# A change to a kernel

A Trainium2 kernel in raw Bass. Each change is traced through the code before it is run; then its result is given, and at the end why.

## The inputs

From the reference program:

~~~python
kernel_name = 'mk_prb_d1_jaxref_r8_2b400a'
_drawn_inputs = setup_inputs
def setup_inputs(seed: int=0):
    np.random.seed(seed)
    _w = jnp.asarray
    def _L0_attn_setup():
        import jax, jax.numpy as jnp
        import numpy as np
        B, S, D, H, F = (4, 1024, 128, 16, 64)
        DK = D // H
        EPS = 1e-06
        def _heads(x, W, b):
            y = jnp.einsum('bsd,de->bse', x, W) + b
            return y.reshape(x.shape[0], x.shape[1], H, DK).transpose(0, 2, 1, 3)
        key = jax.random.key(seed)
        ks = jax.random.split(key, 6)
        scale = 1.0 / np.sqrt(D)
        x = jax.random.normal(ks[0], (B, S, D), dtype=jnp.float32)
        Wq = jax.random.normal(ks[1], (D, D), dtype=jnp.float32) * scale
        Wk = jax.random.normal(ks[2], (D, D), dtype=jnp.float32) * scale
        Wv = jax.random.normal(ks[3], (D, D), dtype=jnp.float32) * scale
        Wo = jax.random.normal(ks[4], (D, D), dtype=jnp.float32) * scale
        rw = jax.random.normal(ks[5], (H, DK, F), dtype=jnp.float32) / np.sqrt(DK)
        zb = jnp.zeros((D,), dtype=jnp.float32)
        return {'x': x, 'Wq': Wq, 'bq': zb, 'Wk': Wk, 'bk': zb, 'Wv': Wv, 'bv': zb, 'Wo': Wo, 'bo': zb, 'rw': rw}
    _L0_attn_in = _L0_attn_setup()
    def _L0_ffn_setup():
        import jax, jax.numpy as jnp
        import numpy as np
        E, H, I = (8, 128, 512)
        B, S = (4, 256)
        key = jax.random.key(seed)
        k0, k1, k2, k3 = jax.random.split(key, 4)
        s = 0.02
        return {'hidden_states': jax.random.normal(k0, (B, S, H), dtype=jnp.float32), 'w1': jax.random.normal(k1, (E, H, I), dtype=jnp.float32) * s, 'b1': jnp.zeros((E, I), dtype=jnp.float32), 'w2': jax.random.normal(k2, (E, I, H), dtype=jnp.float32) * s, 'b2': jnp.zeros((E, H), dtype=jnp.float32), 'wr': jax.random.normal(k3, (H, E), dtype=jnp.float32) * s, 'br': jnp.zeros((E,), dtype=jnp.float32)}
    _L0_ffn_in = _L0_ffn_setup()
    _d = {'L0_attn_x': _L0_attn_in['x'], 'L0_attn_Wq': _L0_attn_in['Wq'], 'L0_attn_bq': _L0_attn_in['bq'], 'L0_attn_Wk': _L0_attn_in['Wk'], 'L0_attn_bk': _L0_attn_in['bk'], 'L0_attn_Wv': _L0_attn_in['Wv'], 'L0_attn_bv': _L0_attn_in['bv'], 'L0_attn_Wo': _L0_attn_in['Wo'], 'L0_attn_bo': _L0_attn_in['bo'], 'L0_attn_rw': _L0_attn_in['rw'], 'L0_ffn_w1': _L0_ffn_in['w1'], 'L0_ffn_b1': _L0_ffn_in['b1'], 'L0_ffn_w2': _L0_ffn_in['w2'], 'L0_ffn_b2': _L0_ffn_in['b2'], 'L0_ffn_wr': _L0_ffn_in['wr'], 'L0_ffn_br': _L0_ffn_in['br']}
    _x0 = _d['L0_attn_x']
    _d['L0_attn_x'] = jax.random.normal(jax.random.fold_in(jax.random.key(seed), 1), (16, 256, 128), dtype=_x0.dtype)
    del _x0
    return _d
def setup_inputs(seed=0):
    import zlib
    import numpy as np
    out = dict(_drawn_inputs(seed))
    spreads = {'L0_attn_bq': (0.0, 0.8),
     'L0_attn_bk': (0.0, 0.8),
     'L0_attn_bv': (0.0, 0.1),
     'L0_attn_bo': (0.0, 0.1),
     'L0_ffn_b1': (0.0, 0.636),
     'L0_ffn_b2': (0.0, 0.1),
     'L0_ffn_br': (0.0, 0.1)}
    factors = {}
    for name, (base, spread) in spreads.items():
        noise = np.random.default_rng([zlib.crc32(name.encode()), seed]).standard_normal(out[name].shape)
        drawn = base * np.exp(spread * noise) if base else spread * noise
        out[name] = jnp.asarray(drawn.astype(out[name].dtype))
    for name, factor in factors.items():
        out[name] = (out[name] * factor).astype(out[name].dtype)
    return out
~~~

## The kernel

This version passes the check below. Parts that the changes do not touch are left out, as marked.

~~~python
from contextlib import ExitStack
import concourse.bass as bass
from concourse import mybir
F32 = mybir.dt.float32
F32R = mybir.dt.float32r
BF16 = mybir.dt.bfloat16
I32 = mybir.dt.int32
ALU = mybir.AluOpType
ACT = mybir.ActivationFunctionType
AX = mybir.AxisListType
P = 128
D = 128
NBATCH, S = 16, 256
K = S // P
TILES = NBATCH * K
ROWS = NBATCH * S
H, DK, F = 16, 8, 64
G = 4
GH = H // G
GD = GH * DK
NC = H * F // P
HD = D // NC
TB = 2 * HD
E, I = 8, 512
IB = I // P
SLOTS = TILES + E - 1
XW = D + 2
CB = 2
CT = CB * K
CN = CB * S
CHUNKS = NBATCH // CB
VW = D + E
RT = 8
AHEAD = 16
PARTS = [(0, 2), (2, 8), (8, AHEAD)]
FIRST_MOVES = 4
KF_MOVES = {i: 1 for i in range(FIRST_MOVES, 14)} | {14: 2}
QF_MOVES = {i: 2 for i in range(FIRST_MOVES, 14)}
# ... lines 39 to 50 stand in the diff
def build(nc, x, Wq, bq, Wk, bk, Wv, bv, Wo, bo, rw, w1, b1, w2, b2, wr, br, out):
    ctx = ExitStack()
    with ctx:
        def sb(name, shape, dt):
            return ctx.enter_context(nc.sbuf_tensor(name, shape, dt))
        def sem(name):
            return ctx.enter_context(nc.semaphore(name))
        def strided(ap, dims):
            return bass.AP(ap.tensor, ap.offset, [list(ap.ap[0])] + [list(d) for d in dims])
        sorted_x = nc.dram_tensor("sorted_x", [SLOTS * P, XW], F32, kind="Internal").ap()
        w1x = nc.dram_tensor("w1x", [E * P, WX], F32, kind="Internal").ap()
        ident = sb("ident", [P, P], F32)
        before = sb("before", [P, P], BF16)
# ... lines 64 to 68 left out
        wo_sb = sb("wo_sb", [P, D], F32)
# ... lines 70 to 77 left out
        ln_eps = sb("ln_eps", [P, 1], F32)
        bias_vro = sb("bias_vro", [P, VW + D], F32)
        bias_v, bias_r, bias_o = bias_vro[:, 0:D], bias_vro[:, D:VW], bias_vro[:, VW:VW + D]
        b2_all = sb("b2_all", [P, E * D], F32)
        b1_in = sb("b1_in", [E * IB, P], F32)
        b1_T = sb("b1_T", [P, E * IB], F32)
        w2_sb = sb("w2_sb", [P, E * IB * D], F32)
        x_all = sb("x_all", [P, NBATCH, K * D], F32)
        rows_all = sb("rows_all", [P, TILES, XW], F32)
        xnT = [sb(f"xnT{n}", [P, CN], F32) for n in range(2)]
        q_all = sb("q_all", [P, NBATCH * S], F32)
        k_all = sb("k_all", [P, NBATCH * S], F32)
        v_all = sb("v_all", [P, TILES, VW], F32)
        logits = v_all[:, :, D:VW]
        v_ones = [sb(f"v_ones{n}", [P, K, NC, 2 * HD], F32) for n in range(2)]
# ... lines 93 to 97 left out
        q_feat = [sb(f"q_feat{n}", [P, NC, S], F32) for n in range(2)]
# ... lines 99 to 101 left out
        ka = [sb(f"ka{n}", [P, S], F32) for n in range(2)]
        pk = [sb(f"pk{n}", [P, S // TB, 2, TB], F32) for n in range(2)]
        pk_tok = sb("pk_tok", [P, 2 * S // TB, TB], F32)
        inv_den = sb("inv_den", [P, 2 * S // TB, 2], F32)
        attn_tok = sb("attn_tok", [P, S], F32)
        attn_T = [sb(f"attn_T{n}", [P, S], F32) for n in range(2)]
        warm = sb("warm", [P, 1], F32)
# ... lines 109 to 126 left out
        slot_no_i = sb("slot_no_i", [P, SLOTS], I32)
        slot_no = sb("slot_no", [P, SLOTS], F32)
        passed = sb("passed", [P, SLOTS, E], F32)
        expert_f = sb("expert_f", [P, SLOTS], F32)
        expert_no = sb("expert_no", [P, SLOTS], I32)
# ... lines 132 to 138 left out
        w1_slot = [sb(f"w1_slot{u}", [P, WX], F32) for u in range(W1_RING)]
# ... lines 140 to 143 left out
        feat = [ctx.enter_context(nc.psum_tensor(f"feat{n}", [P, 1024], F32)) for n in range(2)]
        kv_ps_t = ctx.enter_context(nc.psum_tensor("kv_bank", [P, 512], F32))
        kt_ps_t = ctx.enter_context(nc.psum_tensor("kt_bank", [P, 512], F32))
        o_ps_t = ctx.enter_context(nc.psum_tensor("o_bank", [P, 512], F32))
        w_ps_t = ctx.enter_context(nc.psum_tensor("w_bank", [P, 512], F32))
        xnT_bank = [kv_ps_t[:, :], kt_ps_t[:, :]]
        q_bank = [feat[n][:, 0:CN] for n in range(2)]
        k_bank = [feat[n][:, CN:2 * CN] for n in range(2)]
        v_bank = [t[:, 0:K * VW].rearrange("p (k n) -> p k n", k=K) for t in (o_ps_t, w_ps_t)]
        rank_bank = w_ps_t[:, 0:E * TILES].rearrange("p (e t) -> p e t", e=E)
# ... lines 154 to 159 stand in the diff
        y_bank = [o_ps_t[:, 0:D], kt_ps_t[:, 0:D]]
        zeroed = sem("zeroed")
        ones_made = sem("ones_made")
        eps_ready = sem("eps_ready")
        consts_ready = sem("consts_ready")
        rank_ready = sem("rank_ready")
        mask_ready = sem("mask_ready")
        bits_ready = sem("bits_ready")
        pool_step = sem("pool_step")
        x_in = [sem(f"x_in{c}") for c in range(CHUNKS)]
        wts_in, wo_in, rw_in = sem("wts_in"), sem("wo_in"), sem("rw_in")
        vro_in, b2_in = sem("vro_in"), sem("b2_in")
        b1_loaded, b1_ready, w1x_in = sem("b1_loaded"), sem("b1_ready"), sem("w1x_in")
        w2_in, filled = sem("w2_in"), sem("filled")
        stats_ready, mv_ready, std_ready, rstd_ready = sem("stats_ready"), sem("mv_ready"), sem("std_ready"), sem("rstd_ready")
        xn_ready, xn_dve = sem("xn_ready"), sem("xn_dve")
# ... lines 176 to 187 left out
        kv_ready, bias_ready, ka_ready, pk_ready = sem("kv_ready"), sem("bias_ready"), sem("ka_ready"), sem("pk_ready")
        pk_turned, inv_ready, tok_scaled, tok_ready = sem("pk_turned"), sem("inv_ready"), sem("tok_scaled"), sem("tok_ready")
# ... lines 190 to 192 left out
        w1_in = [sem(f"w1_in{u}") for u in range(W1_RING)]
# ... lines 194 to 201 left out
        def due(eng, s, n):
            if n > 0:
                eng.wait_ge(s, n)
# ... lines 205 to 207 left out
                    if lo <= j < hi:
                        eng.wait_ge(x_part_in[n], 16)
            else:
                eng.wait_ge(slot_in[j % SLOT_RING], 16 * (j // SLOT_RING))
        block = ctx.enter_context(nc.Block(no_gpsimd_drain=True))
        @block.sync
        def _(sp):
# ... lines 215 to 220 stand in the diff
            load_x(1)
            sp.dma_start(wvr_sb[:, 0:D], Wv).then_inc(wts_in, 16)
            sp.dma_start(wvr_sb[:, D:VW], wr).then_inc(wts_in, 16)
            sp.dma_start(bq_col[:, :], bq.rearrange("(p a) -> p a", a=1)).then_inc(wts_in, 16)
            sp.dma_start(bk_col[:, :], bk.rearrange("(p a) -> p a", a=1)).then_inc(wts_in, 16)
            load_x(2)
            for c in range(3, CHUNKS):
                load_x(c)
# ... lines 229 to 234 stand in the diff
            sp.dma_start(w1x[:, 0:I], w1.rearrange("e p n -> (e p) n")).then_inc(w1x_in, 16)
            sp.dma_start(w2_sb[:, :].rearrange("p (e a d) -> p e a d", e=E, a=IB),
                         w2.rearrange("e (a p) d -> p e a d", p=P)).then_inc(w2_in, 16)
            sp.wait_ge(b1_ready, 1)
            sp.dma_start(w1x[:, I:WX].rearrange("(e p) a -> p e a", p=P),
                         b1_T[:, :].rearrange("p (e a) -> p e a", a=IB)).then_inc(w1x_in, 16)
            w1_reg = [sp.alloc_register(f"w1_of{n}") for n in range(2)]
            def load_w1(j):
                sp.reg_load(w1_reg[j % 2], expert_no[0:1, j:j + 1])
                e = sp.snap(w1_reg[j % 2], min_val=0, max_val=E - 1)
                due(sp, hid_ps, j - W1_RING + 1)
                due(sp, hid_ready, IB * (j - W1_RING + 1))
                sp.dma_start(w1_slot[j % W1_RING][:, :], w1x[bass.ds(e * P, P), :]).then_inc(w1_in[j % W1_RING], 16)
            def store_res(b):
                sp.wait_ge(r_ready, b + 1)
                sp.dma_start(out_b[b], res[b % R_RING][:, :]).then_inc(r_stored[b % R_RING], 16)
            def load_x_part(n):
                lo, hi = PARTS[n]
                sp.dma_start(slots_all[:, lo:hi, :], sorted_x[lo * P:hi * P, :].rearrange("(j p) w -> p j w", p=P)) \
                    .then_inc(x_part_in[n], 16)
            def load_slot(j):
                u = j % SLOT_RING
                sp.wait_ge(y_out[(j - SLOT_RING) % Y_RING], 16 * ((j - SLOT_RING) // Y_RING + 1))
                sp.dma_start(slot_rows[u][:, :], sorted_x[j * P:(j + 1) * P, :]).then_inc(slot_in[u], 16)
            for b in range(NBATCH - 6):
                store_res(b)
            sp.wait_ge(w1x_in, 32)
            sp.wait_ge(placed, 3)
            for j in range(W1_RING):
                load_w1(j)
            sp.wait_ge(x_moved, 16 * TILES)
            load_x_part(0)
            load_x_part(1)
            store_res(NBATCH - 6)
# ... lines 269 to 278 stand in the diff
        @block.gpsimd
        def _(pool):
            steps = [0]
            def then(ins):
                steps[0] += 1
                ins.then_inc(pool_step, 1)
                pool.wait_ge(pool_step, steps[0])
            pool.memset(ln_eps[:, :], LN_EPS).then_inc(eps_ready, 1)
            then(pool.memset(ident[:, :], 0.0))
            pool.affine_select(out=ident[:, :], in_=ident[:, :], compare_op=ALU.not_equal, fill=1.0, base=0,
                               pattern=[[-1, P]], channel_multiplier=1).then_inc(consts_ready, 1)
            pool.memset(ones_b[:, :], 1.0).then_inc(consts_ready, 1)
            pool.iota(row_i[:, :], [[0, 1]], base=0, channel_multiplier=1).then_inc(mask_ready, 1)
            def normalise(c):
                pool.wait_ge(rstd_ready, c + 1)
                for t in range(c * CT, c * CT + NORM[c]):
# ... lines 295 to 301 stand in the diff
                normalise(c)
            pool.memset(ones_f[:, :], 1.0).then_inc(ones_made, 1)
            for c in range(4, CHUNKS):
                normalise(c)
            then(pool.memset(before[:, :], 1.0))
            pool.affine_select(out=before[:, :], in_=before[:, :], compare_op=ALU.is_gt, fill=0.0, base=0,
                               pattern=[[1, P]], channel_multiplier=-1).then_inc(mask_ready, 1)
# ... lines 309 to 314 left out
            then(pool.iota(slot_no_i[:, :], [[1, SLOTS]], base=0, channel_multiplier=0))
            pool.tensor_copy(slot_no[:, :], slot_no_i[:, :]).then_inc(mask_ready, 1)
            pool.iota(rows_all[:, :, D + 1:XW].bitcast(I32), [[K * P, NBATCH], [1, K]], base=0, channel_multiplier=K) \
                .then_inc(mask_ready, 1)
            def out_bias(b):
                pool.wait_ge(kv_ready, 2 * (b + 1))
                due(pool, pk_ready, 2 * (b - 1))
                pool.tensor_scalar(o_bias[b % 2][:, :], kv_sum[b % 2][:, :], EPS, den_eps[:, 0:1], ALU.mult, ALU.add) \
                    .then_inc(bias_ready, 1)
            def spread_v(b):
                pool.wait_ge(v_saved, b + 1)
                due(pool, kv_ps, b - 1)
                pool.tensor_tensor(v_ones[b % 2][:, :, :, 0:HD],
                                   v_all[:, K * b:K * (b + 1), 0:D].rearrange("p k (c d) -> p k c d", d=HD),
                                   strided(bias_v, [(0, K), (HD, NC), (1, HD)]), ALU.add).then_inc(v_spread, 1)
            def add_out_bias(b):
                pool.tensor_tensor(x_all[:, b, :], x_all[:, b, :], strided(bias_o, [(0, K), (1, D)]), ALU.add).then_inc(x_biased, 1)
            def move(t):
                pool.indirect_dma_start(sorted_x, bass.IndirectOffsetOnAxis(ap=place_i[:, t:t + 1], axis=0),
                                        rows_all[:, t, :], None).then_inc(x_moved, 16)
            pool.wait_ge(vro_in, 16 * 3)
            spread_v(0)
            pool.wait_ge(xn_dve, CHUNKS)
# ... lines 338 to 343 left out
            for i in range(NBATCH):
# ... lines 345 to 350 left out
                if i + 1 < NBATCH:
# ... lines 352 to 356 left out
                if i < FIRST_MOVES:
                    for b in range(NBATCH // FIRST_MOVES * i, NBATCH // FIRST_MOVES * (i + 1)):
                        add_out_bias(b)
            out_bias(NBATCH - 1)
            def put(j):
                pool.wait_ge(y_ready, j + 1)
                pool.indirect_dma_start(out_rows, bass.IndirectOffsetOnAxis(ap=slot_rows[j % SLOT_RING][:, D + 1:XW].bitcast(I32), axis=0),
                                        y_sb[j % Y_RING], None, bounds_check=ROWS - 1, oob_is_err=False,
                                        compute_op=ALU.add) \
                    .then_inc(y_out[j % Y_RING], 16)
            for u in range(R_RING):
                pool.wait_ge(r_stored[u], 16 * NBATCH // R_RING)
            for j in range(SLOTS):
                put(j)
            for u in range(Y_RING):
                pool.wait_ge(y_out[u], 16 * ((SLOTS - 1 - u) // Y_RING + 1))
# ... lines 373 to 390 stand in the diff
                        n = K * h + k
# ... lines 392 to 404 stand in the diff
                due(pe, q_dve, b)
                for k in range(K):
                    for g in range(G):
                        r = slice(GD * g, GD * (g + 1))
                        at = (g % 2) * 512 + k * GH * F
                        ins = pe.matmul(feat[g // 2][:, at:at + GH * F], k_all[r, b * S + k * P:b * S + (k + 1) * P],
                                        rw_bd[r, :], start=True, stop=True)
                ins.then_inc(kf_ps, 1)
            def q_features(b):
                pe.wait_ge(k_act, b + 1)
                pe.wait_ge(k_dve, b + 1)
                for half in range(2):
                    for g in range(G):
                        r = slice(GD * g, GD * (g + 1))
                        at = (g % 2) * 512 + half * S
                        ins = pe.matmul(feat[g // 2][:, at:at + S], rw_bd[r, half * P:(half + 1) * P],
                                        q_all[r, b * S:(b + 1) * S], start=True, stop=True)
                ins.then_inc(qf_ps, 1)
            def key_values(b):
                s = b % 2
                due(pe, kv_ready, 2 * b)
                pe.wait_ge(v_spread, b + 1)
                for par in range(2):
                    for k in range(K):
                        for j in range(G):
                            ins = pe.matmul(kv_bank[GD * j:GD * (j + 1), par, :], v_ones[s][:, k, 2 * j + par, :],
                                            k_feat[s][:, j * 2 * K + k * 2 + par, :], start=(k == 0), stop=(k == K - 1))
                ins.then_inc(kv_ps, 1)
            def turn(i):
                due(pe, ka_ready, i - 1)
                pe.wait_ge(kv_ready, 2 * i)
                for par in range(2):
                    ins = pe.transpose(kt_bank[:, par * P:(par + 1) * P], kv_T[(i - 1) % 2][:, par, :], ident[:, :])
                ins.then_inc(turn_ps, 1)
            def outputs(b):
                s = b % 2
# ... lines 441 to 450 stand in the diff
            def out_project(b):
                pe.wait_ge(tok_ready, b + 1)
                due(pe, r_ready, b)
                for k in range(K):
                    ins = pe.matmul(wo_bank[:, k * D:(k + 1) * D], attn_T[b % 2][:, k * P:(k + 1) * P], wo_sb[:, :],
                                    start=True, stop=True)
                ins.then_inc(wo_ps, 1)
            pe.wait_ge(rw_in, 16 * H)
            pe.wait_ge(qk_saved, 2 * CHUNKS)
            for i in range(NBATCH):
                k_features(i)
                if i == 1:
                    pe.wait_ge(spread, 2)
                    pe.wait_ge(mask_ready, 9)
                    pe.wait_ge(v_saved, 2 * CHUNKS)
                    pe.matmul(rank_bank, before[:, :], onehot[:, :, :], start=True, stop=False)
                    pe.matmul(rank_bank, ones_b[:, :], earlier[:, :, :], start=False, stop=True)
                    pe.matmul(count_bank, ones_b[:, :], strided(upto[:, 0, TILES - 1:TILES], [(TILES, E)]),
                              start=True, stop=True).then_inc(counted, 1)
                    pe.wait_ge(b1_loaded, 16)
# ... lines 471 to 484 stand in the diff
                pe.reg_load(expert_reg[j % REGS], expert_no[0:1, j:j + 1])
            def expert_in(j):
                return pe.snap(expert_reg[j % REGS], min_val=0, max_val=E - 1)
            def turn_slot(j):
                rows_in(pe, j)
                due(pe, xsT_ready, j - 1)
                pe.transpose(xsT_bank[j % 2], slot_rows[j % SLOT_RING][:, 0:D], ident[:, :]).then_inc(xsT_ps, 1)
            def up(j):
                bank = hid_bank[j % HID]
                pe.wait_ge(w1_in[j % W1_RING], 16 * (j // W1_RING + 1))
                pe.wait_ge(xsT_ready, j + 1)
                due(pe, hid_ready, IB * (j - HID + 1))
                for a in range(IB):
                    ins = pe.matmul(bank[:, a * P:(a + 1) * P], w1_slot[j % W1_RING][:, a * P:(a + 1) * P], xsT[j % X_RING][:, :],
                                    start=True, stop=True)
                ins.then_inc(hid_ps, 1)
            def down(j):
                u, bank = j % H_RING, y_bank[j % 2]
                e = expert_in(j)
                pe.wait_ge(hid_ready, IB * (j + 1))
                due(pe, y_ready, j - 1)
                for a in range(IB):
                    ins = pe.matmul(bank, hidden_T[u][:, a * P:(a + 1) * P], w2_sb[:, bass.ds(e * IB * D + a * D, D)],
                                    start=(a == 0), stop=(a == IB - 1))
                ins.then_inc(y_ps, 1)
            pe.wait_ge(placed, 3)
# ... lines 511 to 527 stand in the diff
            turn_slot(4)
            pe.wait_ge(pk_ready, 2 * NBATCH)
            down(0)
            read_expert(1)
            for j in range(3, SLOTS):
                up(j)
                read_expert(j - 1)
                if j + 2 < SLOTS:
                    turn_slot(j + 2)
                down(j - 2)
            read_expert(SLOTS - 1)
            down(SLOTS - 2)
            down(SLOTS - 1)
        @block.scalar
# ... lines 542 to 549 stand in the diff
                act.activation(std[:, t], meanvar[:, t, 1], ACT.Sqrt, bias=ln_eps[:, 0:1]).then_inc(std_ready, 1)
            def save_xnT(c):
                act.wait_ge(xnT_ps, c + 1)
                due(act, v_ps, 2 * c - 2)
                act.activation(xnT[c % 2][:, :], xnT_bank[c % 2], ACT.Copy).then_inc(xnT_ready, 1)
            def save_qk(c, n):
                bank, bias, dst = ((q_bank, bq_col, q_all), (k_bank, bk_col, k_all))[n]
                act.wait_ge(qk_ps, 2 * c + n + 1)
                act.activation(dst[:, c * CN:(c + 1) * CN], bank[c % 2], ACT.Identity, bias=bias[:, 0:1]).then_inc(qk_saved, 1)
            def save_v(c, h):
                act.wait_ge(v_ps, 2 * c + h + 1)
                at = K * (CB * c + h)
# ... lines 562 to 588 stand in the diff
                due(act, kv_ps, b - 1)
                act.activation(k_feat[s][:, 0:2 * GH, 0:P], feat[0][:, :].rearrange("p (c n) -> p c n", n=P), ACT.Relu) \
                    .then_inc(k_act, 1)
            def q_relu(b):
# ... lines 593 to 607 stand in the diff
                due(act, o_ps, i - 2)
                act.activation(ka[i % 2][:, :], kt_bank[:, 0:S], ACT.Copy).then_inc(ka_ready, 1)
            act.wait_ge(mask_ready, 9)
            for i in range(NBATCH):
                k_relu(i)
                if i == 1:
                    act.wait_ge(gate_in, 1)
# ... lines 615 to 623 stand in the diff
                for a in range(IB):
# ... lines 625 to 632 stand in the diff
            gelu(2)
            for j in range(3, SLOTS):
                gelu(j)
        @block.vector
        def _(dve):
            dve.memset(rw_bd[:, :], 0.0).then_inc(zeroed, 1)
            def row_stats(c):
                dve.wait_ge(x_in[c], 16)
                for t in range(c * CT, (c + 1) * CT):
                    ins = dve.bn_stats(stats[:, t, :], x_all[:, t // K, (t % K) * D:(t % K + 1) * D])
                ins.then_inc(stats_ready, 1)
                dve.wait_ge(stats_ready, c + 1)
                for t in range(c * CT, (c + 1) * CT):
                    ins = dve.bn_aggr(meanvar[:, t, :], stats[:, t, :])
                ins.then_inc(mv_ready, 1)
            def row_scale(c):
                dve.wait_ge(std_ready, c + 1)
                t = slice(c * CT, (c + 1) * CT)
                dve.reciprocal(rstd[:, t], std[:, t]).then_inc(rstd_ready, 1)
            steps = [0]
            def then(ins):
                steps[0] += 1
                ins.then_inc(route, 1)
                dve.wait_ge(route, steps[0])
            def find_top(n):
                dve.wait_ge(v_saved, (n + 1) * RT // K)
                if n == 0:
                    dve.wait_ge(vro_in, 16 * 3)
                then(dve.tensor_tensor(logits[:, n * RT:(n + 1) * RT, :], logits[:, n * RT:(n + 1) * RT, :],
                                       strided(bias_r, [(0, RT), (1, E)]), ALU.add))
                for t in range(n * RT, (n + 1) * RT):
                    ins = dve.max(top8[:, t, :], logits[:, t, :])
                steps[0] += 1
                ins.then_inc(route, 1)
# ... lines 667 to 677 left out
            def normalise(c):
                dve.wait_ge(rstd_ready, c + 1)
                for t in range(c * CT + NORM[c], (c + 1) * CT):
                    ins = dve.tensor_scalar(rows_all[:, t, 0:D], x_all[:, t // K, (t % K) * D:(t % K + 1) * D],
                                            meanvar[:, t, 0:1], rstd[:, t:t + 1], ALU.subtract, ALU.mult)
                ins.then_inc(xn_dve, 1)
            dve.wait_ge(mask_ready, 1)
            then(dve.tensor_scalar(bit_i[:, 0:1], row_i[:, :], 3, 1, ALU.arith_shift_right, ALU.bitwise_and))
            then(dve.tensor_scalar(bit_i[:, 1:2], row_i[:, :], 4, 1, ALU.arith_shift_right, ALU.bitwise_and))
            then(dve.tensor_copy(bit_f[:, :], bit_i[:, :]))
# ... lines 688 to 702 stand in the diff
                        pick(c // 2)
            def scan_rows():
                flat = lambda m: m[:, :, :].rearrange("p e t -> p (e t)")
                then(dve.tensor_tensor_scan(flat(upto), flat(keep), flat(onehot), 0.0, ALU.mult, ALU.add))
            def list_earlier():
                dve.tensor_tensor(earlier[:, :, :], upto[:, :, :], onehot[:, :, :], ALU.subtract).then_inc(spread, 2)
                dve.tensor_tensor(gate_d[:, :], top8[:, :, 1], top8[:, :, 0], ALU.subtract).then_inc(gate_in, 1)
# ... lines 710 to 729 left out
            def compare_slots():
                dve.tensor_tensor(passed[:, :, :], strided(slot_no[:, 0:1], [(1, SLOTS), (0, E)]),
                                  strided(tiles_upto[:, 0:1], [(0, SLOTS), (1, E)]), ALU.is_ge).then_inc(slots_compared, 1)
# ... lines 733 to 736 left out
            def k_relu(b):
                s = b % 2
                dve.wait_ge(kf_ps, b + 1)
                due(dve, kv_ps, b - 1)
                dve.tensor_scalar(k_feat[s][:, 2 * GH:4 * GH, 0:P], feat[1][:, :].rearrange("p (c n) -> p c n", n=P),
                                  0.0, None, ALU.max).then_inc(k_dve, 1)
            def q_relu(b):
# ... lines 744 to 750 stand in the diff
                dve.wait_ge(x_biased, b + 1)
# ... lines 752 to 771 stand in the diff
                due(dve, turn_ps, b - 1)
                due(dve, bias_ready, b - 1)
                for par in range(2):
                    dve.scalar_tensor_tensor(out=kv_T[s][:, par, :], in0=kv_bank[:, par, 0:P],
                                             scalar=kv_bank[:, par, P:P + 1], in1=head_mask[:, :],
                                             op0=ALU.add, op1=ALU.mult,
                                             accum_out=kv_sum[s][:, par:par + 1]).then_inc(kv_ready, 1)
# ... lines 779 to 808 stand in the diff
                dve.tensor_copy(xsT[j % X_RING][:, :], xsT_bank[j % 2]).then_inc(xsT_ready, 1)
            b2_reg = [dve.alloc_register(f"b2_of{n}") for n in range(2)]
            def gate_b2(j):
                dve.reg_load(b2_reg[j % 2], expert_no[0:1, j:j + 1])
                e = dve.snap(b2_reg[j % 2], min_val=0, max_val=E - 1)
                rows_in(dve, j)
                dve.tensor_scalar(gated_b2[j % 2][:, :], b2_all[:, bass.ds(e * D, D)], slot_rows[j % SLOT_RING][:, D:D + 1], None,
                                  ALU.mult).then_inc(b2_gated, 1)
            def finish_y(j):
                dve.wait_ge(y_ps, j + 1)
                dve.wait_ge(b2_gated, j + 1)
                due(dve, y_out[j % Y_RING], 16 * (j // Y_RING))
                dve.scalar_tensor_tensor(out=y_sb[j % Y_RING], in0=y_bank[j % 2],
                                         scalar=slot_rows[j % SLOT_RING][:, D:D + 1], in1=gated_b2[j % 2][:, :],
# ... lines 823 to 835 stand in the diff
            finish_y(0)
            for j in range(3, SLOTS):
                if j + 2 < SLOTS:
                    save_xsT(j + 2)
                gate_b2(j - 2)
                finish_y(j - 2)
            for j in range(SLOTS - 2, SLOTS):
                gate_b2(j)
                finish_y(j)
_NAMES = ["x", "Wq", "bq", "Wk", "bk", "Wv", "bv", "Wo", "bo", "rw", "w1", "b1", "w2", "b2", "wr", "br"]
def kernel(L0_attn_x, L0_attn_Wq, L0_attn_bq, L0_attn_Wk, L0_attn_bk, L0_attn_Wv, L0_attn_bv, L0_attn_Wo, L0_attn_bo,
# ... lines 847 to 858 left out
    out = nc.dram_tensor("out", [NBATCH, S, D], F32, kind="ExternalOutput").ap()
# ... lines 860 to 862 left out
~~~

## The check

Each version is built for the chip and then run in the instruction-level simulator with its race detector on. The run must end, and the outputs must be finite and agree with the reference within bounds. A version can fail by a data race, a semaphore race, a deadlock, NaN or inf, wrong values, a read of memory that it has not written, or a refusal by the build. The simulator fills memory that was never written with NaN and refuses most reads of bytes that still belong to an earlier tile.

## Change 1, to the kernel above

~~~diff
--- before.py
+++ after.py
@@ -39,12 +39,12 @@
 SLOT_RING = AHEAD
 Y_RING = 16
 R_RING = 4
-W1_RING = 4
+W1_RING = 6
 X_RING = 4
 H_RING = 4
 HID = 3
 REGS = 3
-NORM = [2] + [3] * (CHUNKS - 1)
+NORM = [0, 2, 2] + [3] * (CHUNKS - 3)
 WX = I + IB
 LN_EPS = 1e-5
 EPS = 1e-6
@@ -154,6 +154,7 @@
         count_bank = w_ps_t[:, E * TILES:E * TILES + E]
         kv_bank = kv_ps_t[:, 0:2 * (P + 1)].rearrange("p (a n) -> p a n", a=2)
         o_bank, kt_bank, wo_bank = o_ps_t[:, :], kt_ps_t[:, :], w_ps_t[:, 0:K * D]
+        last_bank = feat[0][:, 512:1024]
         b1_bank = w_ps_t[:, 512 - E * IB:512]
         hid_bank = [feat[0][:, 0:I], feat[0][:, I:2 * I], feat[1][:, 0:I]]
         xsT_bank = [feat[1][:, I:I + P], kv_ps_t[:, 0:P]]
@@ -215,6 +216,8 @@
             def load_x(c):
                 sp.dma_start(x_all[:, CB * c:CB * (c + 1), :],
                              x_b[CB * c:CB * (c + 1)].rearrange("b p n -> p b n")).then_inc(x_in[c], 16)
+            def every_row(v):
+                return bass.AP(v.tensor, v.offset, [[0, P]] + [list(d) for d in v.ap])
             load_x(0)
             sp.dma_start(wq_sb[:, :], Wq).then_inc(wts_in, 16)
             sp.dma_start(wk_sb[:, :], Wk).then_inc(wts_in, 16)
@@ -229,6 +232,12 @@
             sp.wait_ge(zeroed, 1)
             for h in range(H):
                 sp.dma_start(rw_bd[h * DK:(h + 1) * DK, (h % GH) * F:(h % GH + 1) * F], rw[h]).then_inc(rw_in, 16)
+            sp.dma_start(bias_v, every_row(bv)).then_inc(vro_in, 16)
+            sp.dma_start(bias_r, every_row(br)).then_inc(vro_in, 16)
+            sp.dma_start(bias_o, every_row(bo)).then_inc(vro_in, 16)
+            sp.dma_start(b1_in[:, :], b1.rearrange("e (a n) -> (e a) n", n=P)).then_inc(b1_loaded, 16)
+            sp.dma_start(b2_all[:, :], every_row(b2.rearrange("e d -> (e d)"))).then_inc(b2_in, 16)
+            sp.dma_start(wo_sb[:, :], Wo).then_inc(wo_in, 16)
             sp.wait_ge(ones_made, 1)
             sp.dma_start(sorted_x.rearrange("(j p) w -> p j w", p=P),
                          strided(ones_f[:, :], [(0, SLOTS), (1, XW)])).then_inc(filled, 16)
@@ -269,10 +278,8 @@
             load_x_part(2)
             for b in range(NBATCH - 5, NBATCH - 1):
                 store_res(b)
-            load_w1(W1_RING)
-            load_w1(W1_RING + 1)
             store_res(NBATCH - 1)
-            for j in range(W1_RING + 2, SLOTS):
+            for j in range(W1_RING, SLOTS):
                 load_w1(j)
                 if j + 2 >= AHEAD and j + 2 < SLOTS:
                     load_slot(j + 2)
@@ -295,7 +302,6 @@
                     ins = pool.tensor_scalar(rows_all[:, t, 0:D], x_all[:, t // K, (t % K) * D:(t % K + 1) * D],
                                              meanvar[:, t, 0:1], rstd[:, t:t + 1], ALU.subtract, ALU.mult)
                 ins.then_inc(xn_ready, 1)
-            normalise(0)
             then(pool.iota(rank_i[:, :, :], [[0, RT], [-1, E]], base=E, channel_multiplier=0))
             pool.tensor_copy(rank_w[:, :, :], rank_i[:, :, :]).then_inc(rank_ready, 1)
             for c in range(1, 4):
@@ -373,18 +379,20 @@
         @block.tensor
         def _(pe):
             def turn_rows(c):
-                pe.wait_ge(xn_ready, c + 1)
+                due(pe, xn_ready, c)
                 pe.wait_ge(xn_dve, c + 1)
                 due(pe, xnT_ready, c - 1)
                 for n in range(CT):
                     ins = pe.transpose(xnT_bank[c % 2][:, n * P:(n + 1) * P], rows_all[:, c * CT + n, 0:D], ident[:, :])
                 ins.then_inc(xnT_ps, 1)
-            def project(c):
+            def project_qk(c):
                 s = c % 2
                 pe.wait_ge(xnT_ready, c + 1)
                 due(pe, qk_saved, 2 * c - 2)
                 pe.matmul(q_bank[s], wq_sb[:, :], xnT[s][:, :], start=True, stop=True).then_inc(qk_ps, 1)
                 pe.matmul(k_bank[s], wk_sb[:, :], xnT[s][:, :], start=True, stop=True).then_inc(qk_ps, 1)
+            def project_v(c):
+                s = c % 2
                 for h in range(CB):
                     due(pe, v_saved, 2 * c - 1 + h)
                     for k in range(K):
@@ -392,13 +400,22 @@
                         ins = pe.matmul(v_bank[h][:, k, :], xnT[s][:, n * P:(n + 1) * P], wvr_sb[:, :],
                                         start=True, stop=True)
                     ins.then_inc(v_ps, 1)
+            def keep_warm(n):
+                for t in range(n):
+                    pe.transpose(xnT_bank[1][:, (t % CT) * P:(t % CT + 1) * P], ident[:, :], ident[:, :])
             pe.wait_ge(consts_ready, 2)
+            keep_warm(20)
             turn_rows(0)
+            keep_warm(4)
             pe.wait_ge(wts_in, 16 * 6)
             for c in range(CHUNKS):
+                if c == 0:
+                    project_qk(c)
                 if c + 1 < CHUNKS:
                     turn_rows(c + 1)
-                project(c)
+                if c > 0:
+                    project_qk(c)
+                project_v(c)
             def k_features(b):
                 s = b % 2
                 due(pe, q_act, b)
@@ -441,10 +458,12 @@
                 pe.wait_ge(ka_ready, b + 1)
                 pe.wait_ge(q_act, b + 1)
                 pe.wait_ge(q_dve, b + 1)
-                due(pe, pk_ready, 2 * b)
+                if b < NBATCH - 1:
+                    due(pe, pk_ready, 2 * b)
+                bank = o_bank if b < NBATCH - 1 else last_bank
                 for par in range(2):
                     for j in range(G):
-                        ins = pe.matmul(o_bank[GD * j:GD * (j + 1), par * S:(par + 1) * S],
+                        ins = pe.matmul(bank[GD * j:GD * (j + 1), par * S:(par + 1) * S],
                                         ka[(b + 1) % 2][:, par * P + GD * j:par * P + GD * (j + 1)],
                                         q_feat[s][:, 2 * j + par, :], start=True, stop=True)
                 ins.then_inc(o_ps, 1)
@@ -471,14 +490,14 @@
                     pe.transpose(b1_bank, b1_in[:, :], ident[0:E * IB, 0:E * IB]).then_inc(counted, 1)
                 if i >= 2:
                     outputs(i - 2)
+                if i >= 1:
+                    turn(i)
+                q_features(i)
                 if i == 3:
                     pe.wait_ge(placed, 1)
                     pe.wait_ge(wo_in, 16)
                 if i >= 3:
                     out_project(i - 3)
-                q_features(i)
-                if i >= 1:
-                    turn(i)
                 key_values(i)
             expert_reg = [pe.alloc_register(f"expert{n}") for n in range(REGS)]
             def read_expert(j):
@@ -511,17 +530,17 @@
             pe.wait_ge(w2_in, 16)
             pe.wait_ge(q_act, NBATCH)
             pe.wait_ge(q_dve, NBATCH)
-            turn_slot(0)
             outputs(14)
             turn(16)
+            out_project(13)
+            turn_slot(0)
+            outputs(15)
             turn_slot(1)
-            out_project(13)
-            outputs(15)
             up(0)
             out_project(14)
+            out_project(15)
             turn_slot(2)
             up(1)
-            out_project(15)
             turn_slot(3)
             up(2)
             read_expert(0)
@@ -542,8 +561,6 @@
         def _(act):
             act.wait_ge(eps_ready, 1)
             act.activation(warm[:, :], ln_eps[:, :], ACT.Sqrt)
-            def every_row(v):
-                return bass.AP(v.tensor, v.offset, [[0, P]] + [list(d) for d in v.ap])
             def deviation(c):
                 act.wait_ge(mv_ready, c + 1)
                 t = slice(c * CT, (c + 1) * CT)
@@ -562,27 +579,25 @@
                 act.activation(v_all[:, at:at + K, :], v_bank[h], ACT.Copy) \
                     .then_inc(v_saved, 1)
             deviation(0)
+            save_xnT(0)
             deviation(1)
-            act.dma_start(bias_v, every_row(bv)).then_inc(vro_in, 16)
-            act.dma_start(bias_r, every_row(br)).then_inc(vro_in, 16)
-            act.dma_start(bias_o, every_row(bo)).then_inc(vro_in, 16)
-            act.dma_start(b1_in[:, :], b1.rearrange("e (a n) -> (e a) n", n=P)).then_inc(b1_loaded, 16)
-            act.dma_start(b2_all[:, :], every_row(b2.rearrange("e d -> (e d)"))).then_inc(b2_in, 16)
-            act.dma_start(wo_sb[:, :], Wo).then_inc(wo_in, 16)
             deviation(2)
             act.wait_ge(wts_in, 16 * 6)
-            save_xnT(0)
             for c in range(CHUNKS):
+                if c == 0:
+                    save_qk(c, 0)
                 if c + 1 < CHUNKS:
                     save_xnT(c + 1)
-                save_qk(c, 0)
+                if c > 0:
+                    save_qk(c, 0)
                 save_qk(c, 1)
-                if c == CHUNKS - 3:
-                    act.activation(warm[:, :], ln_eps[:, :], ACT.Exp)
+                if c == 0:
+                    deviation(3)
                 for h in range(CB):
                     save_v(c, h)
-                if c + 3 < CHUNKS:
-                    deviation(c + 3)
+                if c + 4 < CHUNKS:
+                    deviation(c + 4)
+            act.activation(warm[:, :], ln_eps[:, :], ACT.Exp)
             def k_relu(b):
                 s = b % 2
                 act.wait_ge(kf_ps, b + 1)
@@ -593,15 +608,17 @@
                 s = b % 2
                 act.wait_ge(qf_ps, b + 1)
                 due(act, o_ps, b - 1)
-                act.activation(q_feat[s][:, 0:NC // 2, :].rearrange("p c n -> p (c n)"), feat[0][:, :], ACT.Relu) \
+                act.activation(q_feat[s][:, 0:NC // 2, :].rearrange("p c n -> p (c n)"), feat[0][:, :], ACT.Relu)
+                act.activation(q_feat[s][:, NC // 2:3 * NC // 4, :].rearrange("p c n -> p (c n)"), feat[1][:, 0:512], ACT.Relu) \
                     .then_inc(q_act, 1)
             def save_outputs(b):
                 s = b % 2
                 act.wait_ge(o_ps, b + 1)
                 act.wait_ge(bias_ready, b + 1)
                 due(act, pk_turned, b - 1)
+                bank = o_bank if b < NBATCH - 1 else last_bank
                 for par in range(2):
-                    act.activation(pk[s][:, :, par, :], o_bank[:, par * S:(par + 1) * S].rearrange("p (t r) -> p t r", r=TB), ACT.Identity,
+                    act.activation(pk[s][:, :, par, :], bank[:, par * S:(par + 1) * S].rearrange("p (t r) -> p t r", r=TB), ACT.Identity,
                                    bias=o_bias[s][:, par:par + 1]).then_inc(pk_ready, 1)
             def save_turned(i):
                 act.wait_ge(turn_ps, i)
@@ -615,9 +632,9 @@
                     act.activation(gate_e[:, :], gate_d[:, :], ACT.Exp).then_inc(gate_exp, 1)
                 if i >= 2:
                     save_outputs(i - 2)
-                q_relu(i)
                 if i >= 1:
                     save_turned(i)
+                q_relu(i)
             def gelu(j):
                 act.wait_ge(hid_ps, j + 1)
                 due(act, y_ps, j - H_RING + 1)
@@ -625,8 +642,8 @@
                     act.activation(hidden_T[j % H_RING][:, a * P:(a + 1) * P], hid_bank[j % HID][:, a * P:(a + 1) * P], ACT.Gelu,
                                    bias=w1_slot[j % W1_RING][:, I + a:I + a + 1]).then_inc(hid_ready, 1)
             act.activation(warm[:, :], ln_eps[:, :], ACT.Gelu)
+            save_turned(16)
             save_outputs(14)
-            save_turned(16)
             save_outputs(15)
             gelu(0)
             gelu(1)
@@ -688,15 +705,15 @@
             then(dve.tensor_copy(head_mask[:, F:P], strided(bit_f[:, 0:1], [(0, F)])))
             then(dve.tensor_scalar(head_mask[:, 0:F], head_mask[:, F:P], -1.0, 1.0, ALU.mult, ALU.add))
             dve.tensor_scalar(den_eps[:, :], bit_f[:, 1:2], EPS, None, ALU.mult).then_inc(bits_ready, 1)
-            for c in range(3):
+            for c in range(4):
                 row_stats(c)
                 row_scale(c)
                 normalise(c)
             for c in range(CHUNKS):
-                if c + 3 < CHUNKS:
-                    row_stats(c + 3)
-                    row_scale(c + 3)
-                    normalise(c + 3)
+                if c + 4 < CHUNKS:
+                    row_stats(c + 4)
+                    row_scale(c + 4)
+                    normalise(c + 4)
                 if c % 2 == 1:
                     find_top(c // 2)
                     if c + 1 < CHUNKS:
@@ -744,7 +761,7 @@
                 s = b % 2
                 dve.wait_ge(qf_ps, b + 1)
                 due(dve, o_ps, b - 1)
-                dve.tensor_scalar(q_feat[s][:, NC // 2:NC, :].rearrange("p c n -> p (c n)"), feat[1][:, :],
+                dve.tensor_scalar(q_feat[s][:, 3 * NC // 4:NC, :].rearrange("p c n -> p (c n)"), feat[1][:, 512:1024],
                                   0.0, None, ALU.max).then_inc(q_dve, 1)
             def residual(b):
                 dve.wait_ge(wo_ps, b + 1)
@@ -752,20 +769,20 @@
                 due(dve, r_stored[b % R_RING], 16 * (b // R_RING))
                 dve.tensor_tensor(res[b % R_RING][:, :].rearrange("p (k d) -> p k d", k=K), wo_bank.rearrange("p (k d) -> p k d", k=K),
                                   x_all[:, b, :].rearrange("p (k d) -> p k d", k=K), ALU.add).then_inc(r_ready, 1)
-            def token_rows(b):
-                s = b % 2
+            def turn_tokens(b):
                 dve.wait_ge(pk_ready, 2 * (b + 1))
                 dve.transpose(pk_tok[:, :, :].rearrange("p n r -> p (n r)"),
-                              pk[s][:, :, :, :].rearrange("p t a r -> p (t a r)")).then_inc(pk_turned, 1)
+                              pk[b % 2][:, :, :, :].rearrange("p t a r -> p (t a r)")).then_inc(pk_turned, 1)
                 dve.wait_ge(pk_turned, b + 1)
                 dve.reciprocal(inv_den[:, :, :], strided(pk_tok[:, 0, HD:HD + 1], [(TB, 2 * S // TB), (DK, 2)])).then_inc(inv_ready, 1)
+            def scale_tokens(b):
                 dve.wait_ge(inv_ready, b + 1)
                 dve.tensor_tensor(strided(attn_tok[:, 0:1], [(HD, 2 * S // TB), (DK, 2), (1, DK)]),
                                   strided(pk_tok[:, 0, 0:1], [(TB, 2 * S // TB), (DK, 2), (1, DK)]),
                                   strided(inv_den[:, 0, 0:1], [(2, 2 * S // TB), (1, 2), (0, DK)]), ALU.mult).then_inc(tok_scaled, 1)
                 dve.wait_ge(tok_scaled, b + 1)
                 due(dve, wo_ps, b - 1)
-                dve.transpose(attn_T[s][:, :], attn_tok[:, :]).then_inc(tok_ready, 1)
+                dve.transpose(attn_T[b % 2][:, :], attn_tok[:, :]).then_inc(tok_ready, 1)
             def mask_kv(b):
                 s = b % 2
                 dve.wait_ge(kv_ps, b + 1)
@@ -779,30 +796,30 @@
             dve.wait_ge(mask_ready, 9)
             for i in range(NBATCH):
                 k_relu(i)
-                if i >= 1:
-                    mask_kv(i - 1)
+                if i >= 2:
+                    turn_tokens(i - 2)
                 if i == 0:
                     pick(CHUNKS // 2 - 1)
                     scan_rows()
                 q_relu(i)
                 if i == 0:
                     list_earlier()
+                if i >= 2:
+                    scale_tokens(i - 2)
+                if i >= 4:
+                    residual(i - 4)
+                mask_kv(i)
                 if i == 1:
                     count_slots()
                     find_first()
-                if i >= 2:
-                    token_rows(i - 2)
                 if i == 2:
                     place_rows()
-                if i >= 3:
-                    residual(i - 3)
                 if i == 3:
                     place_gates()
                 if i == 4:
                     compare_slots()
                 if i == 5:
                     name_experts()
-            mask_kv(NBATCH - 1)
             def save_xsT(j):
                 dve.wait_ge(xsT_ps, j + 1)
                 due(dve, hid_ps, j - X_RING + 1)
@@ -823,13 +840,16 @@
                                          op0=ALU.mult, op1=ALU.add).then_inc(y_ready, 1)
             dve.wait_ge(b2_in, 16)
             save_xsT(0)
+            residual(12)
+            turn_tokens(14)
+            scale_tokens(14)
+            residual(13)
+            turn_tokens(15)
+            scale_tokens(15)
+            residual(14)
+            residual(15)
             save_xsT(1)
-            token_rows(14)
-            residual(13)
-            token_rows(15)
-            residual(14)
             save_xsT(2)
-            residual(15)
             save_xsT(3)
             save_xsT(4)
             gate_b2(0)
~~~

### Trace

1. Hunks in order.
 - Constants: `W1_RING` goes from 4 to 6, and `NORM = [0, 2, 2] + [3] * 5`.
 - `last_bank = feat[0][:, 512:1024]` is a new name for a PSUM bank.
 - SP gains `every_row` and six loads (`vro_in`, `b1_loaded`, `b2_in`, `wo_in`) that ACT used to issue.
 - SP tail: `load_w1` calls are regrouped.
 - Pool: `normalise(0)` is removed.
 - PE front: `due(pe, xn_ready, c)`, `project` split in two, and `keep_warm` into the kt bank.
 - PE `outputs`: batch 15 goes to `last_bank`.
 - PE loop: `turn(i)` and `q_features(i)` precede `out_project(i - 3)`.
 - PE tail: `out_project`, `turn_slot` and `outputs` are reordered.
 - ACT: the order of deviations and saves changes, `q_relu` gains half of `feat[1]`, and `save_turned` comes before `q_relu`.
 - DVE: a prologue of four chunks, a half-size `q_relu`, `token_rows` split, `mask_kv(i)` at the end of a trip, `residual(i - 4)`, and a new tail order.

2. `NORM` has 1+2+5 = 8 entries for `CHUNKS` = 8. With `NORM[0]` = 0, DVE normalises tiles 0..3 of chunk 0 and Pool does none. Pool raises `xn_ready` for chunks 1..7, so its values are 1..7. `due(pe, xn_ready, c)` asks for nothing at c=0, 1 at c=1 and 7 at c=7, and all are met. Pool lines 338 to 343 are left out; whether one of them counts `xn_ready` cannot be seen.

3. Can the front hang?
 - `deviation(0)` lets DVE reach `normalise(0)`, `xn_dve` = 1, and `turn_rows(0)` runs. `save_xnT(0)` follows, then `deviation(1)` and `deviation(2)`.
 - `project_qk(0)` needs `xnT_ready` 1, which is present. `save_xnT(1)` needs `turn_rows(1)`, hence `xn_dve` 2 and `xn_ready` 1, both available after `deviation(1)`.
 - `deviation(3)` needs `mv_ready` 4, which DVE gives after `normalise(2)`.
 - Middle trip c=3: DVE's `find_top(1)` waits for `v_saved` 8, and ACT's `save_v(3, 1)` gives that without needing anything later from DVE.
 The front runs through.

4. Does `keep_warm` touch a bank in use? It writes `xnT_bank[1]`, the kt bank, 512 columns, before `turn_rows(1)` on the same queue. The Trainium skill's PSUM page says matmuls complete in program order. ACT reads only the kv bank in that span. `ident` is covered by `consts_ready` 2.

5. Are the split projections still guarded? `xnT[c % 2]` is overwritten under `due(act, v_ps, 2 * c - 2)`, which is `project_v(c-2)` finished, after its q and k matmuls. `q_bank[s]` and `k_bank[s]` are guarded by `qk_saved` 2c-2. Both hold at c=2 (values 2 and 2).

6. `q_relu`: ACT now reads `feat[0]` and `feat[1][:, 0:512]`; DVE reads `feat[1][:, 512:1024]`. Each half of `feat[1]` is a full 2 KiB bank, so the engines do not share one. Columns 0:4, 4:6 and 6:8 of `q_feat` cover `NC` = 8. `q_act` sits on the second activation, and ACT is strict FIFO by the PSUM page, so the count covers both. `k_features` waits for `q_act` and `q_dve`.

7. The loop, trip i=8.
 - PE `outputs(6)` needs `ka_ready` 7, given in trip 7.
 - `turn(8)` needs `kv_ready` 16, which is `mask_kv(7)` at the end of DVE's trip 7.
 - `out_project(5)` needs `tok_ready` 6 (`scale_tokens(5)`, DVE trip 7) and `r_ready` 5 (`residual(4)`, DVE trip 8). `residual(4)` needs `wo_ps` 5, from `out_project(4)` in PE trip 7, and precedes `mask_kv(8)` on DVE. `mask_kv(8)` waits for `key_values(8)`, which follows `out_project(5)`.
 There is no cycle here. The last trip, i=15, likewise runs `out_project(12)` with `r_ready` 12 from `residual(11)`. The loop leaves `r_ready` = 12, since `residual(i - 4)` reaches only 11.

8. The split of `token_rows`: `pk_tok` is written by `turn_tokens(b)` after DVE has waited for `tok_scaled` b in `scale_tokens(b - 1)`. `inv_ready` is waited for at the start of `scale_tokens(b)`. Both orders hold.

9. `last_bank` is also `hid_bank[1]`. Could `up(1)` overwrite it before `save_outputs(15)` reads it? `up(1)` follows `out_project(15)`, which waits for `tok_ready` 16, hence `turn_tokens(15)` and `pk_ready` 32. That wait closes the overwrite. `outputs(15)` itself writes after `q_act` 16, so ACT's last read of `feat[0]` is done.

10. The tail waits, with the counts from step 7. PE runs `outputs(14)`, `turn(16)`, `out_project(13)`, `turn_slot(0)`.
 - `outputs(14)`: `pk_ready` 28 comes from `save_outputs(13)` in ACT's trip 15. Met.
 - `turn(16)`: `kv_ready` 32 and `ka_ready` 15. Met.
 - `out_project(13)`: `tok_ready` 14 is met by `scale_tokens(13)` in DVE's trip 15. Then `due(pe, r_ready, b)` with b=13 asks for `r_ready` ≥ 13.

11. Who raises `r_ready` to 13? Only `residual` carries `.then_inc(r_ready, 1)` among the printed lines, and `store_res(b)` counting `b + 1` agrees with one increment per batch. So `residual(12)` is needed. It is now in the DVE tail: `dve.wait_ge(b2_in, 16)`, `save_xsT(0)`, `residual(12)`.

12. Can `save_xsT(0)` finish first? It begins with `dve.wait_ge(xsT_ps, j + 1)`, that is `xsT_ps` ≥ 1. The increment on `xsT_ps` is in `turn_slot`, and the first call, `turn_slot(0)`, now stands after `out_project(13)` on PE. PE waits in `out_project(13)` for DVE's `residual(12)`, while DVE waits in `save_xsT(0)` for PE's `turn_slot(0)`. Each wait sits on an in-order queue ahead of the instruction that would release the other. In the code before the change, `residual(12)` ran in loop trip 15 and `turn_slot(0)` preceded `out_project(13)`, so neither half of the cycle existed.

13. Remaining places. SP loads w1 slots 0..5 without a ring wait. Slot 6 waits for `hid_ps` 1 and `hid_ready` 4, matching a ring of 6. `load_slot(j + 2)` still starts at slot 16. Two more w1 slots add 2 × 516 × 4 = 4128 bytes per partition; the total cannot be formed from the printed lines. ACT's `save_turned(16)` before `save_outputs(14)` needs only `turn_ps` 16 and `o_ps` 14, which PE has issued.

14. Weighing: the data guards traced hold, but the PE and DVE tails wait on each other on every schedule. No timing avoids the cycle, because `r_ready` stays at 12 and `xsT_ps` at 0. A build refusal over space is possible but has no printed support. The forecast is a deadlock at `out_project(13)` against `save_xsT(0)`.

Verdict before the run: it deadlocks (chance of passing: 3 in 100).

### Result

The version deadlocked.

~~~text
DeadlockException: Deadlock detected!
simulate(): machine quiescent with 16 timeline(s) still parked — deadlock:
  Core 0: PE waits for DVE, DVE waits for PE.
  Core 0: PE is stuck at I-2180 (Matmult, kernel.py:474): r_ready (Sem166) is 12 and must be >= 13. DVE I-5115 (TensorTensor, kernel.py:770) would add 1, but comes 2 instructions after I-5111, where DVE is stuck; 3 more instructions would add to it.
  Core 0: DVE is stuck at I-5111 (TensorCopy, kernel.py:826): xsT_ps (Sem196) is 0 and must be >= 1. PE I-2183 (Matmult, kernel.py:510) would add 1, but comes 2 instructions after I-2180, where PE is stuck; 38 more instructions would add to it.
  Core 0: ACT is stuck at I-4291 (EventSemaphore, just before kernel.py:621): o_ps (Sem152) is 15 and must be >= 16. PE I-2194 (Matmult, kernel.py:466) would add 1, but comes 11 instructions after I-2180, where PE is stuck.
  Core 0: SP is stuck at I-186 (DMACopy, kernel.py:259): r_ready (Sem166) is 12 and must be >= 13. DVE I-5115 (TensorTensor, kernel.py:770) would add 1, but comes 2 instructions after I-5111, where DVE is stuck; 3 more instructions would add to it.
  Core 0: PL is stuck at I-934 (EventSemaphore, just before kernel.py:369): r_stored0 (Sem167) i
~~~

## Trying a fix

Step 12 found this: line 474 is the `r_ready` wait of `out_project(13)`, 12 against 13, and DVE's I-5111 at line 826 is `save_xsT(0)`, with `xsT_ps` 0 against 1. `residual(12)` must precede that wait; PE's new order can stay.

~~~diff
--- before.py
+++ after.py
@@ -840,6 +840,6 @@
                                          op0=ALU.mult, op1=ALU.add).then_inc(y_ready, 1)
             dve.wait_ge(b2_in, 16)
+            residual(12)
             save_xsT(0)
-            residual(12)
             turn_tokens(14)
             scale_tokens(14)
~~~

`residual(12)` needs `wo_ps` 13, given in PE's trip 15, so `r_ready` reaches 13 and `turn_slot(0)` can follow. Later, `up(0)` needs only `save_xsT(0)`, `out_project(14)` needs `residual(13)`, `out_project(15)` needs `residual(14)`, and `up(1)` needs `save_xsT(1)` after `residual(15)`; each producer's inputs come earlier on PE. The swap adds no count or space. A race in the tail that never ran remains the main risk. Chance of passing: 88 in 100.

The patched version passed the check.

The run confirms that the swap clears the deadlock and that the tail behind it ends without a race; the patched version was not run on a chip. It cures the fault, gives up only `save_xsT(0)` standing ahead of `residual(12)`, and keeps the rest of the change.

Two phrases overstate. "must precede that wait": on PE, `turn_slot(0)` ahead of `out_project(13)` would also open the cycle by the printed waits. "`up(0)` needs only `save_xsT(0)`": it also waits for `w1_in`.

## Why change 1 failed

Two in-order queues deadlock when each holds a wait ahead of the increment that the other is waiting for. In the kernel before the change, `residual(i - 3)` in trip 15 and the early `turn_slot(0)` protected these lines; either alone broke the cycle.

A chip would hang too (not run): the code's waits form the cycle, and the Trainium skill's PSUM page has VectorE's queue strictly FIFO and matmuls in program order.

The trace in hindsight. Steps 10 to 12 decided it, and they hold against the message and the run of the patched version.

Step 2 left Pool's omitted lines open and step 13 could not form the space total. The failing run shows that the build succeeded, so the 4128 extra bytes fit, and that PE passed the front and the loop without a stop. The message also bears out step 13's view of ACT: it stands at `o_ps` 15 wanting 16, past `save_turned(16)` and `save_outputs(14)`.

Step 9's guard on `last_bank` was not reached in the failing run. The patched version keeps that order, `up(1)` after `out_project(15)`, and its pass agrees with the step.

To carry over. When a change delays work in a software-pipelined loop by one trip or reorders the drain after it, recount each semaphore at loop exit. Then check that no increment still owed on one engine sits behind a wait that another engine releases only after its own wait for that increment.
